# A change to a kernel

A Trainium2 kernel in raw Bass. Each change is traced through the code before it is run; then its result is given, and at the end why.

## The inputs

From the reference program:

~~~python
kernel_name = 'mk_flamingo_gated_d2_seqx_r8_8a50b4'
~~~

The reference program's inputs, by name, type and shape:

~~~text
x: float32 [8, 128, 128]
ctx_1024: float32 [8, 128, 128]
mask_Bx1xSxS2_ik1: int32 [8, 1, 128, 128]
mask_BxS2_if1: int32 [8, 128]
g_xattn: float32 [2]
g_ffn: float32 [2]
L0_xattn_w_out: float32 [128, 128]
L0_xattn_b_out: float32 [128]
L0_ffn_gate_w1: float32 [128, 128]
L0_ffn_gate_b1: float32 [128]
L0_ffn_gate_w2: float32 [8, 128]
L0_ffn_gate_b2: float32 [8]
L0_ffn_W1: float32 [512, 128]
L0_ffn_b1: float32 [512]
L0_ffn_W2: float32 [128, 512]
L0_ffn_b2: float32 [128]
L0_ffn_TW1: float32 [8, 512, 128]
L0_ffn_Tb1: float32 [8, 512]
L0_ffn_TW2: float32 [8, 128, 512]
L0_ffn_Tb2: float32 [8, 128]
L1_xattn_Wq_w: float32 [128, 128]
L1_xattn_Wq_b: float32 [128]
L1_xattn_Wk_w: float32 [128, 128]
L1_xattn_Wk_b: float32 [128]
L1_xattn_Wv_w: float32 [128, 128]
L1_xattn_Wv_b: float32 [128]
L1_ffn_w_router: float32 [16, 128]
L1_ffn_gate_up_proj: float32 [16, 128, 512]
L1_ffn_down_proj: float32 [16, 256, 128]
L1_ffn_w_gate: float32 [256, 128]
L1_ffn_w_up: float32 [256, 128]
L1_ffn_w_down: float32 [128, 256]
~~~

## The kernel

This version passes the check below. Parts that the changes do not touch are left out, as marked.

~~~python
from contextlib import ExitStack
import concourse.bass as bass
from concourse import mybir
ALU = mybir.AluOpType
ACT = mybir.ActivationFunctionType
F32 = mybir.dt.float32
BF16 = mybir.dt.bfloat16
I32 = mybir.dt.int32
U32 = mybir.dt.uint32
X = mybir.AxisListType.X
P = 128
MASKED_L0 = -1.0e22
# ... lines 13 to 17 left out
def flamingo_gated_blocks(nc, a, out):
    B, S, D = a["x"].shape
    HEADS = 16
    HD = D // HEADS
    E0, F0, _ = a["L0_ffn_TW1"].shape
    FC = F0 // P
    RO = P // E0
    E1, _, F1X2 = a["L1_ffn_gate_up_proj"].shape
    F1 = F1X2 // 2
    C1 = F1 // P
    assert S == P and D == P and B == 8 and HD * HEADS == D
    SCALE = float(D) ** -0.5
    HG = 4
    HB = HD + 1
    VAL_STEP = P + HB
    UB = HEADS // HG
    UNITS = UB * B
# ... lines 35 to 40 stand in the diff
    FILLS = REGION * E1 // (P * FILL_ROWS) + 1
    TURNS = 3
    EXPERTS_IN = 2 * E0 + E1 // 2 + E1 // 4
    assert EXTRAS == 8 and E1 == 16
    ctx = ExitStack()
    with ctx:
        def sb(name, shape, dt=F32):
            return ctx.enter_context(nc.sbuf_tensor(name, shape, dt))
        def ps(name, n=1):
            return ctx.enter_context(nc.psum_tensor(name, [P, 512 * n], F32))
        score_banks = [ps(f"bank{i}") for i in range(3)]
# ... lines 52 to 57 stand in the diff
        mask_i = early[:, 0:8, :].bitcast(I32)
        pad_i = early[:, 8:16, :].bitcast(I32)
        w_raw = early[:, 16:35, :]
        mW2T = early[:, 0:32, :].rearrange("p (b c) (q r) -> p b c q r", b=B, r=RO)
# ... lines 62 to 66 left out
        b_out = sb("b_out", [P, D])
        b_v = sb("b_v", [P, D])
        gates = sb("gates", [P, 4])
        tgate = sb("tgate", [P, 4])
# ... lines 71 to 76 left out
        tb2 = sb("tb2", [E0 + 1, D])
        tw1 = sb("tw1", [P, F0 // RO, D])
        tw2 = sb("tw2", [P, D // RO, F0])
        gate_up = sb("gate_up", [P, E1, 2 * F1])
        down = sb("down", [P, E1, C1, D])
        ident = sb("ident", [P, P])
        ident_b = sb("ident_b", [P, P], BF16)
        before = sb("before", [P, P], BF16)
# ... lines 85 to 94 left out
        full_tiles = sb("full_tiles", [P, E1, EXTRAS - 1])
        extra_no = sb("extra_no", [P, EXTRAS])
        extra_base = sb("extra_base", [P, EXTRAS, E1])
        lower = sb("lower", [P, E1, E1])
# ... lines 99 to 103 left out
        kT = sb("kT", [P, B, P])
# ... lines 105 to 149 left out
        count = sb("count", [P, E1])
        over = sb("over", [P, E1, EXTRAS - 1])
        extra = sb("extra", [P, E1])
        tmp_ee = sb("tmp_ee", [P, E1, E1])
        first = sb("first", [P, E1])
        first_rows = sb("first_rows", [P, E1])
        end = sb("end", [P, E1])
        begun = sb("begun", [P, EXTRAS, E1])
        ended = sb("ended", [P, EXTRAS, E1])
        extra_at = sb("extra_at", [P, EXTRAS, E1])
        extra_row = sb("extra_row", [P, EXTRAS])
        extra_row_i = sb("extra_row_i", [P, EXTRAS], I32)
        extra_expert = sb("extra_expert", [P, EXTRAS])
        loop_expert = sb("loop_expert", [P, EXTRAS + 1], I32)
        loops_i = sb("loops_i", [P, 1], I32)
        x_rows = sb("x_rows", [P, B, ROW])
        sharedT = tw1[:, 0:C1 * B, :].rearrange("p (c b) t -> p c b t", b=B)
        silu_sh = [tw1[:, 16 + 4 * i:20 + 4 * i, :].rearrange("p c t -> p (c t)") for i in range(4)]
        tail = tw2[:, :, :].rearrange("p q (c t) -> p (q c) t", t=P)
        xs_T = [tail[:, i, :] for i in range(2)]
# ... lines 170 to 175 stand in the diff
        LOADS = [(0, 2), (2, 5), (5, E1)]
        SHARED = [(0, 0, 2, 3), (1, 0, 5, 0), (0, 1, 6, 7), (1, 1, 1, 4)]
# ... lines 178 to 183 stand in the diff
            bq_scaled wout_scaled x_plus_bout vh_scaled pad_copied pad_made mask_made
            var_ready rstd_ready rstd1_ready xn_written rows_T rows_T_out_v rows_T_out_s
            pre_ready pre_out_v pre_out_s keys_made vals_made
            scores max_made probs_made probs_T probs_T_out heads_out heads_T_out heads_back o_normed o_T o_T_out
            projected x1_made xn2_made xn2_T xn2_T_out gate_hidden gate_summed
            gate_out g_made g_spread g_mixed mb1_made g_rows_made mixed mixed_out hidden gelu_made ffn_out x2_made
# ... lines 190 to 198 stand in the diff
            return v.rearrange("(a d) -> a d", a=1)
        def as_col(v):
            return v.rearrange("(d a) -> d a", a=1)
# ... lines 202 to 218 left out
        PARTS = [(0, 1), (1, 4), (4, 8)]
# ... lines 220 to 251 left out
        def _(sp):
            def load(dst, src, s, **kw):
                sp.dma_start(dst, src, **kw).then_inc(sem[s], 16)
            def load_x(i):
                rows = slice(*PARTS[i])
                load(x[:, rows, :], a["x"][rows].rearrange("b s d -> s b d"), f"x_loaded{i}")
            def load_mask(h):
                rows = slice(4 * h, 4 * h + 4)
# ... lines 260 to 285 left out
            sp.wait_ge(sem["mask_made"], 2)
            load(mask_next[32:P, 4:8, :], mask_b[0:P - 32, 4:8, :], "mask_turned1")
            load(mask_next[0:32, 4:8, :], mask_b[P - 32:P, 4:8, :], "mask_turned1")
            begun = [0]
            def load_in_turn(dst, src):
                turn, n = begun[0] % TURNS, begun[0] // TURNS
                if n:
                    sp.wait_ge(sem[f"in_turn{turn}"], 16 * n)
                load(dst, src, f"in_turn{turn}")
                begun[0] += 1
# ... lines 296 to 299 left out
            for e in range(0, E1, 2):
                load_in_turn(gate_up[:, e:e + 2, :], a["L1_ffn_gate_up_proj"][e:e + 2].rearrange("e h f -> h e f"))
            for e in range(0, E1, 4):
                load_in_turn(down[:, e:e + 4, :, :], a["L1_ffn_down_proj"][e:e + 4].rearrange("e (c f) h -> f e c h", c=C1))
            sp.wait_ge(sem["empty_made"], 3)
            regions = sorted_rows[0:E1 * REGION, :].rearrange("(p t r) d -> p t (r d)", p=P, r=FILL_ROWS)
            for n in range(FILLS - 1):
                load_in_turn(regions[:, n, :], empty_rows[:, :, :].rearrange("p r d -> p (r d)"))
            load_in_turn(sorted_rows[E1 * REGION:E1 * REGION + P, :], empty_rows[:, 0, :])
            sp.wait_ge(sem["rows_sorted"], 16 * B)
            tiles_in = sorted_rows[0:E1 * REGION, :].rearrange("(e t p) d -> t p e d", e=E1, p=P)[0]
# ... lines 311 to 320 stand in the diff
                load(sorted_in[:, E1 + j, :], sorted_rows[bass.ds(row, P), :], "extras_loaded")
            loops = sp.value_load(loops_i[0:1, 0:1], min_val=1, max_val=EXTRAS)
# ... lines 323 to 329 stand in the diff
            def step(i):
                steps[0] += 1
                i.then_inc(sem["pool_step"], 1)
                pool.wait_ge(sem["pool_step"], steps[0])
# ... lines 334 to 389 left out
            pool.tensor_copy(bq_rows[:], b_q[:, 0:1].to_broadcast([P, P])).then_inc(sem["bq_spread"], 1)
# ... lines 391 to 395 left out
            pool.tensor_scalar(w_t[:, WO, :], w_t[:, WO, :], tgate[:, 0:1], None, ALU.mult).then_inc(sem["wout_scaled"], 1)
# ... lines 397 to 417 left out
            pool.memset(loop_expert[:], E1 - 1).then_inc(sem["consts_made"], 1)
            pool.tensor_scalar(pad_f[:], pad_i, 0.0, MASKED_L1, ALU.is_equal, ALU.mult).then_inc(sem["pad_copied"], 1)
# ... lines 420 to 426 left out
            pool.memset(empty_rows[:, :, 0:D], 0.0).then_inc(sem["empty_made"], 1)
            pool.memset(empty_rows[:, :, D + 1:ROW], 0.0).then_inc(sem["empty_made"], 1)
# ... lines 429 to 449 left out
            pool.tensor_scalar(vh[:], vh[:], tgate[:, 1:2], None, ALU.mult).then_inc(sem["vh_scaled"], 1)
# ... lines 451 to 455 left out
            def third_rstd(b):
                pool.wait_ge(sem["var3_ready"], b + 1)
                step(pool.tensor_tensor(var_ln[:, b:b + 1], mv[:, 2, b, 1:2], eps[:], ALU.add))
                pool.tensor_tensor(rstd[:, 2, b:b + 1], var_ln[:, b:b + 1], minus_half[:], ALU.pow
                                   ).then_inc(sem["rstd3_pool"], 1)
            def fourth_norm(b):
                pool.wait_ge(sem["var4_ready"], b + 1)
                step(pool.tensor_tensor(var_ln[:, b:b + 1], mv[:, 3, b, 1:2], eps[:], ALU.add))
                step(pool.tensor_tensor(rstd[:, 3, b:b + 1], var_ln[:, b:b + 1], minus_half[:], ALU.pow))
                pool.tensor_scalar(x_rows[:, b, 0:D], x[:, b, :], mv[:, 3, b, 0:1], rstd[:, 3, b:b + 1],
                                   ALU.subtract, ALU.mult).then_inc(sem["xn4_pool"], 1)
# ... lines 467 to 472 left out
            for b in range(B):
                pool.wait_ge(sem["routed"], 1 if b < 4 else b // 2)
                pool.wait_ge(*xn4_done(b))
                pool.indirect_dma_start(
                    out=sorted_rows, in_=x_rows[:, b, :], in_offset=None,
                    out_offset=bass.IndirectOffsetOnAxis(ap=slot_i[:, b:b + 1].bitcast(U32), axis=0)
                ).then_inc(sem["rows_sorted"], 16)
            def scatter_rows(rows, token, ready, done):
# ... lines 481 to 495 stand in the diff
        def _(act):
            A = nc.scalar.activation
            steps = [0]
            def step(i):
                steps[0] += 1
                i.then_inc(sem["scalar_step"], 1)
                act.wait_ge(sem["scalar_step"], steps[0])
            def inv_std(n, rows, done):
                step(A(var_ln[:, rows], mv[:, n, rows, 1], ACT.Ln, bias=eps[:, 0:1]))
                A(rstd[:, n, rows], var_ln[:, rows], ACT.Exp, scale=-0.5).then_inc(sem[done], 1)
# ... lines 506 to 510 left out
            def empty_group(what, j):
                n, at = group(what, j), GROUPS[group(what, j)][3]
                act.wait_ge(sem["pre_ready"], n + 1)
                if what == "k":
                    act.wait_ge(sem["small_loaded"], 11 * 16)
                    i = A(kT[:, 4 * j:4 * j + 4, :], in_bank(at), ACT.Identity, bias=b_k[:, 0:1])
                elif what == "m":
                    i = A(keys1[:, 4 * j:4 * j + 4, :], in_bank(at), ACT.Copy)
                elif what == "cT":
# ... lines 520 to 542 left out
            def o_T_out(b):
                act.wait_ge(sem["o_T"], b + 1)
                A(oT[:], bank[6][:, 2 * P:3 * P], ACT.Copy).then_inc(sem["o_T_out"], 1)
            def xn2_T_out(b):
                act.wait_ge(sem["xn2_T"], b + 1)
                A(xnT[:, b, :], bank[7][:, 0:P], ACT.Copy).then_inc(sem["xn2_T_out"], 1)
# ... lines 549 to 553 left out
            def heads_out(b):
# ... lines 555 to 557 left out
                A(o_headsT[:], in_bank(5, 2), ACT.Copy).then_inc(sem["heads_T_out"], 1)
            def last_T_out():
                act.wait_ge(sem["probs_T"], UNITS)
                act.wait_ge(sem["heads_out"], UNITS - 4)
                A(probsT[1][:, HG:2 * HG, :], in_bank(4), ACT.Copy).then_inc(sem["last_T_out"], 1)
            for p in range(PAIRS):
# ... lines 564 to 576 left out
                if p == 0:
                    act.wait_ge(sem["gates_loaded"], 32)
                    A(tgate[:], gates[:], ACT.Tanh).then_inc(sem["tanh_made"], 1)
# ... lines 580 to 596 left out
            A(gT[:], bank[5][0:E0, 0:B], ACT.Identity, scale=1.0 / S, bias=b_g2[:, 0:1]).then_inc(sem["g_made"], 1)
# ... lines 598 to 605 left out
            def score_exp(q):
                group = slice(*GROUP[q])
                act.wait_ge(sem["logit_max_made"], q + 1)
                A(score[:, group], logit_max[:, group], ACT.Exp, scale=-1.0).then_inc(sem["exp_made"], 1)
# ... lines 610 to 621 left out
            def p1_T_out(b):
# ... lines 623 to 625 left out
                A(p1T[b % 2][:], bank[6][:, 0:P], ACT.Copy).then_inc(sem["probs1_T_out"], 1)
            def x2_T_out(b):
                act.wait_ge(sem["x2_T"], b + 1)
                A(xnT[:, b, :], bank[2 + b % 2][:, 0:P], ACT.Copy).then_inc(sem["x2_T_out"], 1)
            def x3_T_out(b):
                if b >= B - 2:
                    act.wait_ge(sem["x3_T"], b - B + 3)
                    A(x3T[b % 2][:], bank[2 + b % 2][:, P:2 * P], ACT.Copy).then_inc(sem["x3_T_out"], 1)
            def xn4_T_out(b):
                act.wait_ge(sem["xn4_T"], b + 1)
                A(xnT[:, b, :], bank[7][:, 0:P], ACT.Copy).then_inc(sem["xn4_T_out"], 1)
# ... lines 637 to 684 left out
            def shared_silu(i):
                act.wait_ge(sem["shared_hidden"], 2 * i + 1)
                A(silu_sh[i], bank[SHARED[i][2]][:], ACT.Silu).then_inc(sem["shared_silu"], 1)
            for i in range(4):
                shared_silu(i)
            def tile_T_out(t):
                act.wait_ge(sem["tile_T"], t + 1)
# ... lines 692 to 702 stand in the diff
            tile_T_out(2)
            tile_silu(1)
# ... lines 705 to 711 stand in the diff
            with act.Fori(1, loops + 1) as i:
# ... lines 713 to 724 stand in the diff
            def step(i):
                steps[0] += 1
                i.then_inc(sem["vector_step"], 1)
                v.wait_ge(sem["vector_step"], steps[0])
# ... lines 729 to 731 left out
            def normed(n, b, done):
                v.tensor_scalar(xn[:, b, :], x[:, b, :], mv[:, n, b, 0:1], rstd[:, n, b:b + 1],
                                ALU.subtract, ALU.mult).then_inc(sem[done], 1)
            v.wait_ge(sem["ident_made"], 1)
            step(v.tensor_reduce(head_of[:], ident[:, :].rearrange("p (h d) -> p h d", d=HD), X, ALU.add))
            v.tensor_reduce(quad_of[:], head_of[:, :].rearrange("p (g h) -> p h g", h=HG), X, ALU.add
                            ).then_inc(sem["heads_made"], 1)
            v.tensor_reduce(same_row[:], ident[:, :].rearrange("p (e r) -> p r e", r=RO), X, ALU.add
                            ).then_inc(sem["vector_step"], 1)
            step(v.tensor_copy(spread[:, :].rearrange("p (e r) -> p e r", r=RO),
                               ident[0:E0, 0:E0].unsqueeze(2).to_broadcast([E0, E0, RO])))
            steps[0] += 1
            v.wait_ge(sem["vector_step"], steps[0])
# ... lines 745 to 760 left out
            def empty_group(what, j):
                n, at = group(what, j), GROUPS[group(what, j)][3]
                v.wait_ge(sem["pre_ready"], n + 1)
                rows = slice(4 * j, 4 * j + 4)
# ... lines 765 to 793 left out
            v.tensor_tensor(keys[0], bank[3][:, 0:P].unsqueeze(1).to_broadcast([P, HG, P]),
                            quad_of[:, :].unsqueeze(2).to_broadcast([P, HG, P]), ALU.mult).then_inc(sem["keys_made"], 1)
# ... lines 796 to 812 left out
            def x1(b):
                v.wait_ge(sem["projected"], b + 1)
                v.wait_ge(sem["x_plus_bout"], 1)
                v.tensor_tensor(x[:, b, :], bank[7][:, P:2 * P], x[:, b, :], ALU.add).then_inc(sem["x1_made"], 1)
# ... lines 817 to 826 left out
            for p in range(PAIRS):
                for u in (2 * p, 2 * p + 1):
                    v.wait_ge(sem["scores"], u + 1)
                    v.tensor_reduce(neg_max[:, u, :], in_bank(score_bank(u)), X, ALU.max, negate=True).then_inc(sem["max_made"], 1)
# ... lines 831 to 868 left out
            v.tensor_tensor(g_mix[:], g_col[:, :].unsqueeze(2).to_broadcast([P, B, RO]),
                            same_row[:, :].unsqueeze(1).to_broadcast([P, B, RO]), ALU.mult).then_inc(sem["g_mixed"], 1)
            empty_group("r", 1)
            w1_rows = w_t[:, W1:W1 + FC, :].rearrange("p c (q r) -> p (c q) r", r=RO)
            for m in range(16):
                if m == MB1_AT:
                    v.wait_ge(sem["mb1_out"], 1)
                    v.tensor_tensor(mb1[:], bank[7][:, 0:FC * B].rearrange("p (c b) -> p c b", b=B),
                                    b_1[:, :].unsqueeze(2).to_broadcast([P, FC, B]), ALU.add).then_inc(sem["mb1_made"], 1)
                v.wait_ge(sem["mixed"], m + 1)
                src = bank[3 + m % 4][:, :].rearrange("p (j b r) -> p j b r", b=B, r=RO)
                if m < 8:
                    to = mW1T[:, :, 4 * m:4 * m + 4, :]
                    base = w1_rows[:, 4 * m:4 * m + 4, :]
                else:
                    f, h = divmod(m - 8, 2)
                    to = mW2T[:, :, f, 4 * h:4 * h + 4, :]
                    base = w_t[:, W2 + f, :].rearrange("p (q r) -> p q r", r=RO)[:, 4 * h:4 * h + 4, :]
                v.tensor_tensor(to.rearrange("p b j r -> p j b r"), src, base.unsqueeze(2).to_broadcast([P, 4, B, RO]),
                                ALU.add).then_inc(sem["mixed_out"], 1)
# ... lines 889 to 915 left out
            def route_score(q):
# ... lines 917 to 919 left out
                v.reciprocal(x_rows[:, group, D + 1], score[:, group]).then_inc(sem["vector_step"], 1)
                steps[0] += 1
            def route_slots(q):
# ... lines 923 to 926 left out
                v.scalar_tensor_tensor(out=slot_i[:, group], in0=choice[:, group], scalar=float(REGION), in1=rank[:, group],
                                       op0=ALU.mult, op1=ALU.add).then_inc(sem["routed"], 1)
            def x2(b):
                v.wait_ge(sem["ffn_out"], b + 1)
                v.scalar_tensor_tensor(out=x[:, b, :], in0=bank[b % 2][:, 0:P], scalar=tgate[:, 2:3],
                                       in1=x[:, b, :], op0=ALU.mult, op1=ALU.add).then_inc(sem["x2_made"], 1)
# ... lines 933 to 935 left out
            def scaled_max(b):
# ... lines 937 to 940 left out
                v.tensor_reduce(neg_max1[:, b:b + 1], p1[:, b, :], X, ALU.max, negate=True).then_inc(sem["max1_made"], 1)
# ... lines 942 to 944 left out
            def x3(b):
                v.wait_ge(sem["rden1_made"], b + 1)
                v.wait_ge(sem["attn1"], b + 1)
                v.scalar_tensor_tensor(out=x[:, b, :], in0=bank[6][:, P:2 * P], scalar=rden1[:, b:b + 1],
                                       in1=x[:, b, :], op0=ALU.mult, op1=ALU.add).then_inc(sem["x3_made"], 1)
# ... lines 950 to 952 left out
            def xn4(b):
                if b >= XN4_POOL:
                    v.wait_ge(sem["rstd4_ready"], b + 1 - XN4_POOL)
                    v.tensor_scalar(x_rows[:, b, 0:D], x[:, b, :], mv[:, 3, b, 0:1], rstd[:, 3, b:b + 1],
                                    ALU.subtract, ALU.mult).then_inc(sem["xn4_made"], 1)
# ... lines 958 to 1013 left out
            route_max(2)
            xn4(6)
            route_score(2)
# ... lines 1017 to 1051 stand in the diff
                    step(v.tensor_tensor(over[:], count[:, :].unsqueeze(2).to_broadcast([P, E1, EXTRAS - 1]), full_tiles[:],
                                         ALU.is_ge))
                    step(v.tensor_reduce(extra[:], over[:], X, ALU.add))
                elif n == 1:
                    step(v.tensor_tensor(tmp_ee[:], lower[:], extra[:, :].unsqueeze(1).to_broadcast([P, E1, E1]), ALU.mult))
                elif n == 2:
                    step(v.tensor_reduce(first[:], tmp_ee[:], X, ALU.add))
                elif n == 3:
                    step(v.tensor_tensor(end[:], first[:], extra[:], ALU.add))
                    step(v.tensor_tensor(begun[:], extra_no[:, :].unsqueeze(2).to_broadcast(by_extra),
                                         first[:, :].unsqueeze(1).to_broadcast(by_extra), ALU.is_ge))
                elif n == 4:
                    step(v.tensor_tensor(ended[:], extra_no[:, :].unsqueeze(2).to_broadcast(by_extra),
                                         end[:, :].unsqueeze(1).to_broadcast(by_extra), ALU.is_ge))
                    step(v.tensor_reduce(extra_expert[:], ended[:], X, ALU.add))
                elif n == 5:
                    step(v.tensor_scalar(loop_expert[:, 1:EXTRAS + 1], extra_expert[:], float(E1 - 1), None, ALU.min))
                    step(v.tensor_tensor(begun[:], begun[:], ended[:], ALU.subtract))
                elif n == 6:
                    step(v.scalar_tensor_tensor(out=extra_at[:], in0=first[:, :].unsqueeze(1).to_broadcast(by_extra),
                                                scalar=-float(P), in1=extra_base[:], op0=ALU.mult, op1=ALU.add))
                    step(v.tensor_tensor(extra_at[:], extra_at[:], begun[:], ALU.mult))
                elif n == 7:
                    step(v.tensor_reduce(extra_row[:], extra_at[:], X, ALU.add))
# ... lines 1076 to 1081 stand in the diff
            v.wait_ge(sem["tiles_loaded1"], 16)
            tile_copy(2)
# ... lines 1084 to 1115 stand in the diff
            def transpose(to, rows):
                n = rows.shape[0]
                return pe.transpose(to, rows, ident[0:n, 0:n])
            def col(i, n=1):
                return slice(i * P, (i + n) * P)
            BUSY = {("cT", 0): 6, ("cT", 1): 1, ("xn", 0): 3}
            def keep_busy(n):
                for _ in range(n):
                    mm(bank[2][:, 0:P], ident[:], ident[:], start=True, stop=True)
            def run_group(what, j):
                n, (_, _, _, at, e) = group(what, j), GROUPS[group(what, j)]
# ... lines 1127 to 1135 left out
                to = bank[at]
                if what == "cT":
                    pe.wait_ge(sem[f"c_loaded{j}"], 16)
                    for m, b in enumerate(range(*PARTS[j])):
                        i = transpose(to[:, col(m)], c[:, b, :])
# ... lines 1141 to 1179 left out
            def scores(p):
# ... lines 1181 to 1187 left out
                for u in (2 * p, 2 * p + 1):
# ... lines 1189 to 1194 left out
                    for j in range(4):
                        to = slice(32 * j, 32 * j + 32)
# ... lines 1197 to 1200 left out
                for u in (2 * p, 2 * p + 1):
                    rows = slice(32 * (u % UB), 32 * (u % UB) + 32)
# ... lines 1203 to 1245 left out
            def project(b):
# ... lines 1247 to 1252 left out
                mm(bank[7][:, col(1)], oT[:], w_t[:, WO, :], start=True, stop=True).then_inc(sem["projected"], 1)
            def gate(b):
                pe.wait_ge(sem["xn2_T_out"], b + 1)
                mm(bank[7][:, col(1)], w_t[:, GW1, :], xnT[:, b, :], start=True, stop=True).then_inc(sem["gate_hidden"], 1)
# ... lines 1257 to 1307 left out
            mm(bank[5][0:E0, 0:B], gate2T[:], h_sum[:], start=True, stop=True).then_inc(sem["gate_out"], 1)
# ... lines 1309 to 1344 left out
            def ranks(q):
# ... lines 1346 to 1351 left out
                for b in range(hi - 1):
                    first = max(b + 1 - lo, 0)
# ... lines 1354 to 1365 left out
            def shared_first(k):
                for w, to, half in FIRST_HALF[k:k + 1]:
                    if half == 0:
                        pe.wait_ge(*((sem["x3_T_out"], to - 1) if to in (2, 3) else (sem["max1_made"], B) if to == 5 else (sem["routed"], 1)))
                        pe.wait_ge(sem["xn4_T_out"], 4)
                    i = shared_half(w, 0, to, half)
                    if half == 1:
                        i.then_inc(sem["shared_hidden"], 1)
            def shared_part(w, h, to):
                mm(bank[to][:], w_t[:, w, :], xnT[:, 4 * h:4 * h + 4, :], start=True, stop=True
                   ).then_inc(sem["shared_hidden"], 1)
            def ffn(b):
# ... lines 1378 to 1383 left out
                mm(o, g_rows[:, b, :], tb2[:], start=False, stop=True).then_inc(sem["ffn_out"], 1)
# ... lines 1385 to 1389 left out
            def scores1(b):
# ... lines 1391 to 1393 left out
                mm(bank[4 + b % 2][:, 0:P], xnT[:, b, :], keys1[:, b, :], start=True, stop=True).then_inc(sem["scores1"], 1)
# ... lines 1395 to 1404 left out
            def attn(b):
                pe.wait_ge(sem["probs1_T_out"], b + 1)
                mm(bank[6][:, col(1)], p1T[b % 2][:], vh[:, b, :], start=True, stop=True).then_inc(sem["attn1"], 1)
            def xn4_T(b):
# ... lines 1409 to 1411 left out
                transpose(bank[7][:, 0:P], x_rows[:, b, 0:D]).then_inc(sem["xn4_T"], 1)
            def logits(b):
                q = 0 if b < 4 else b // 2 - 1
                lo, hi = GROUP[q]
                if q < 2:
                    pe.wait_ge(sem["xn4_T_out"], b + 1)
                    rows = xnT[:, b, :]
                else:
                    pe.wait_ge(sem["x3_T_out"], b - B + 3)
                    rows = x3T[b % 2][:]
# ... lines 1422 to 1502 left out
            pe.wait_ge(sem["counted"], 1)
            shared_part(WU + 1, 1, 4)
            def shared_down(h):
                pe.wait_ge(sem["shared_act"], 2 * h + 2)
                for b in range(4 * h, 4 * h + 4):
# ... lines 1508 to 1510 left out
                    n.then_inc(sem["shared_out"], 1)
            shared_down(0)
            shared_down(1)
            pe.wait_ge(sem["acc_made"], 4)
# ... lines 1515 to 1517 left out
            pe.wait_ge(sem["acc_made"], B)
            def tile_transpose(t):
                pe.wait_ge(sem["tile_copied"], t + 1)
                transpose(bank[t % 2][:, 0:P], xs_in[t % 2][:]).then_inc(sem["tile_T"], 1)
            def tile_hidden(t):
                pe.wait_ge(sem["tile_T_out"], t + 1)
                for at, half, done in ((2, 0, "tile_gate"), (4, F1, "tile_up")):
                    for f in range(C1):
                        n = mm(bank[at + t % 2][:, col(f)], gate_up[:, t, half + f * P:half + f * P + P], xs_T[t % 2],
                               start=True, stop=True)
                    n.then_inc(sem[done], 1)
            def tile_down(t):
                pe.wait_ge(sem["tile_act"], t + 1)
                if t >= 2:
                    pe.wait_ge(sem["y_ready"], t - 1)
                for f in range(C1):
                    n = mm(bank[6 + t % 2][:, 0:P], act_T[t % 2][:, f, :], down[:, t, f, :], start=(f == 0), stop=(f == C1 - 1))
                n.then_inc(sem["tile_y"], 1)
# ... lines 1536 to 1538 left out
            tile_transpose(2)
            tile_hidden(1)
            for t in range(FIXED):
# ... lines 1542 to 1569 stand in the diff
        'L1_xattn_Wk_w', 'L1_xattn_Wk_b', 'L1_xattn_Wv_w', 'L1_xattn_Wv_b', 'L1_ffn_w_router', 'L1_ffn_gate_up_proj',
        'L1_ffn_down_proj', 'L1_ffn_w_gate', 'L1_ffn_w_up', 'L1_ffn_w_down']
def kernel(**inputs):
    import numpy as _np
# ... lines 1574 to 1578 left out
    for name in _INS:
        arr = _np.ascontiguousarray(inputs[name])
        arrays[f"in_{name}"] = arr
        args[name] = nc.dram_tensor(f"in_{name}", arr.shape, _mybir.dt.from_np(arr.dtype), kind="ExternalInput").ap()
    out = nc.dram_tensor("out_x", inputs["x"].shape, _mybir.dt.float32, kind="ExternalOutput").ap()
# ... lines 1584 to 1586 left out
~~~

## The check

Each version is built for the chip and then run in the instruction-level simulator with its race detector on. The run must end, and the outputs must be finite and agree with the reference within bounds. A version can fail by a data race, a semaphore race, a deadlock, NaN or inf, wrong values, a read of memory that it has not written, or a refusal by the build. The simulator fills memory that was never written with NaN and refuses most reads of bytes that still belong to an earlier tile. The race detector takes semaphore waits and drains, with what follows from them, as order. Queue order serves between TensorE's matmuls and transposes, except in the row-tile case below; on another engine it does not order a compute instruction's write after an earlier compute instruction's read, whatever the distance. It also counts as data races, when nothing orders them, two engines on one PSUM bank and 32-partition quadrant, reads included; two matmuls from different row tiles of one tiling mode into one bank and quadrant; and two Pool instructions in which different Q7 cores both read or both write the same 16 partitions, the cores being counted from each operand's start partition. A wait on an engine's compute instruction covers its earlier compute instructions. Most reads of SBUF or PSUM bytes last written under another tensor's name are refused, padding included.

## Change 1, to the kernel above

~~~diff
--- before.py
+++ after.py
@@ -35,6 +35,7 @@
     REGION = B * S
     RSTD3_POOL, XN4_POOL = 0, 5
     FIXED = E1 - 1
+    LOOPS_AT = FIXED - 4
     EXTRAS = B * S // P
     ROW = D + 2
     FILL_ROWS = 8
@@ -52,6 +53,7 @@
         pair_T = ps("pair_T", 2)
         bank = score_banks + [pair_T[:, 0:512], pair_T[:, 512:1024]] + [ps(f"bank{i}") for i in range(5, 8)]
         sorted_rows = nc.dram_tensor("sorted_rows", (E1 * REGION + P, ROW), F32, kind="Internal").ap()
+        y_tok = nc.dram_tensor("y_tok", (B * S, D), F32, kind="Internal").ap()
         x = sb("x", [P, B, D])
         c = sb("c", [P, B, D])
         early = sb("early", [P, 35, P])
@@ -170,6 +172,7 @@
         silu_g = [tail[:, 2 + 2 * i:4 + 2 * i, :].rearrange("p c t -> p (c t)") for i in range(2)]
         act_T = [tail[:, 6 + 2 * i:8 + 2 * i, :] for i in range(2)]
         w_tile = tail[:, 10:14, :]
+        down_tile = tail[:, 14 + E1:16 + E1, :]
         y_out = [tail[:, 14 + i, :] for i in range(E1)]
         TILES = E1 + EXTRAS
         sorted_in = early[:, :, :].rearrange("p c t -> p (c t)")[:, 0:TILES * ROW].rearrange("p (t r) -> p t r", r=ROW)
@@ -178,6 +181,9 @@
         SHARED_OUT = (2, 3, 5, 0, 6, 7, 1, 4)
         xs_in = [sb(f"xs_in{i}", [P, D]) for i in range(2)]
         token_x = sb("token_x", [P, 1], I32)
+        y_back = kT
+        y_by_row = y_tok.rearrange("(b s) d -> s b d", b=B)
+        out_by_row = out.rearrange("b s d -> s b d")
         names = """gates_loaded x_loaded0 x_loaded1 x_loaded2 c_loaded0 c_loaded1 c_loaded2 mask_loaded0 mask_loaded1 mask_turned0 mask_turned1 w_loaded small_loaded in_turn0 in_turn1 in_turn2
             vector_step scalar_step pool_step
             ident_made consts_bf16 consts_made eps_made empty_made heads_made spread_made tanh_made
@@ -190,9 +196,9 @@
             var3_ready rstd3_ready rstd3_pool x2_T x2_T_out wq_centred last_T_out mb1_out router_centred bq_spread scores1 max1_made probs1 rden1_made probs1_T probs1_T_out
             attn1 x3_made var4_ready rstd4_ready xn4_made xn4_pool x3_T x3_T_out xn4_T xn4_T_out
             logits logit_max_made exp_made one_hot_made ranks routed counted loops_made rows_sorted
-            shared_hidden shared_silu shared_act shared_out acc_made acc_out
-            tiles_loaded0 tiles_loaded1 tiles_loaded2 extras_loaded tile_copied w_copied tile_T tile_T_out tile_gate tile_up tile_silu tile_act
-            tile_y y_ready scatter_begun all_scattered x_scattered y_scattered""".split()
+            shared_hidden shared_silu shared_act shared_out acc_made
+            tiles_loaded0 tiles_loaded1 tiles_loaded2 extras_loaded tile_copied w_copied down_copied tile_T tile_T_out tile_gate tile_up tile_silu tile_act
+            tile_y y_ready scatter_begun all_scattered y_loaded0 y_loaded1 y_loaded2 y_loaded3 out_made out_stored x_scattered y_scattered""".split()
         sem = {n: ctx.enter_context(nc.semaphore(n)) for n in names}
         block = ctx.enter_context(nc.Block())
         def as_row(v):
@@ -311,10 +317,6 @@
             for i in range(len(LOADS)):
                 lo, hi = LOADS[i]
                 load(sorted_in[:, lo:hi, :], tiles_in[:, lo:hi, :], f"tiles_loaded{i}")
-            out_rows = out.rearrange("b s d -> s b d")
-            for h in range(2):
-                sp.wait_ge(sem["acc_made"], 4 * h + 4)
-                load(out_rows[:, 4 * h:4 * h + 4, :], x[:, 4 * h:4 * h + 4, :], "acc_out")
             sp.wait_ge(sem["loops_made"], 1)
             for j in range(EXTRAS):
                 row = sp.value_load(extra_row_i[0:1, j:j + 1], min_val=0, max_val=E1 * REGION)
@@ -323,7 +325,12 @@
             sp.wait_ge(sem["y_scattered"], 16 * FIXED)
             sp.wait_ge(sem["x_scattered"], 16 * loops)
             sp.sem_inc(sem["all_scattered"], 1)
-            sp.wait_ge(sem["acc_out"], 32)
+            for n in (0, 2):
+                load(y_back[:, 2 * n:2 * n + 2, :], y_by_row[:, 2 * n:2 * n + 2, :], f"y_loaded{n}")
+            for n in (0, 2):
+                sp.wait_ge(sem["out_made"], n + 1)
+                load(out_by_row[:, 2 * n:2 * n + 2, :], y_back[:, 2 * n:2 * n + 2, :], "out_stored")
+            sp.wait_ge(sem["out_stored"], 64)
         @block.gpsimd
         def _(pool):
             steps = [0]
@@ -481,15 +488,14 @@
                 pool.wait_ge(sem["y_ready"], ready)
                 pool.sem_inc(sem["scatter_begun"], 1)
                 pool.indirect_dma_start(
-                    out=out.rearrange("b s d -> (b s) d"), in_=rows, in_offset=None, bounds_check=B * S - 1,
-                    oob_is_err=False, compute_op=ALU.add,
+                    out=y_tok, in_=rows, in_offset=None, bounds_check=B * S - 1, oob_is_err=False,
                     out_offset=bass.IndirectOffsetOnAxis(ap=token.bitcast(U32), axis=0)
                 ).then_inc(done, 16)
-            pool.wait_ge(sem["acc_out"], 32)
             for t in range(FIXED):
                 scatter_rows(y_out[t], sorted_in[:, t, D:D + 1], t + 1, sem["y_scattered"])
-            pool.wait_ge(sem["loops_made"], 1)
-            loops = pool.value_load(loops_i[0:1, 0:1], min_val=1, max_val=EXTRAS)
+                if t == LOOPS_AT:
+                    pool.wait_ge(sem["loops_made"], 1)
+                    loops = pool.value_load(loops_i[0:1, 0:1], min_val=1, max_val=EXTRAS)
             with pool.Fori(1, loops + 1) as i:
                 scatter_rows(y_out[FIXED], token_x[:, 0:1], FIXED + i, sem["x_scattered"])
         @block.scalar
@@ -692,11 +698,13 @@
                 A(xs_T[t % 2], bank[t % 2][:, 0:P], ACT.Copy).then_inc(sem["tile_T_out"], 1)
             def w_copy(e):
                 A(w_tile.rearrange("p c f -> p (c f)"), e, ACT.Copy).then_inc(sem["w_copied"], 1)
+            def down_copy(e):
+                A(down_tile.rearrange("p c d -> p (c d)"), e, ACT.Copy).then_inc(sem["down_copied"], 1)
             def tile_silu(t):
                 act.wait_ge(sem["tile_gate"], t + 1)
                 A(silu_g[t % 2], bank[2 + t % 2][:, 0:F1], ACT.Silu).then_inc(sem["tile_silu"], 1)
             wait_in_turn(act, EXPERTS_IN)
-            w_copy(gate_up[:, FIXED, :])
+            down_copy(down[:, FIXED, :, :].rearrange("p c d -> p (c d)"))
             tile_T_out(0)
             tile_T_out(1)
             tile_silu(0)
@@ -705,7 +713,7 @@
             for t in range(FIXED):
                 if t + 3 <= FIXED:
                     tile_T_out(t + 3)
-                if t + 2 < FIXED:
+                if t + 2 <= FIXED:
                     tile_silu(t + 2)
             act.wait_ge(sem["loops_made"], 1)
             loops = act.value_load(loops_i[0:1, 0:1], min_val=1, max_val=EXTRAS)
@@ -713,12 +721,19 @@
                 _, e = nc.values_load_multi_w_load_instructions(
                     loop_expert[0:1, bass.ds(i, 1)], engines=(mybir.EngineType.Activation,), min_val=0, max_val=E1 - 1,
                     skip_runtime_bounds_check_because="a count, and clamped to the last expert where it is computed")
-                act.wait_ge(sem["tile_gate"], FIXED + i)
-                A(silu_g[1], bank[3][:, 0:F1], ACT.Silu).then_inc(sem["tile_silu"], 1)
                 act.wait_ge(sem["tile_up"], FIXED + i)
                 w_copy(gate_up[:, bass.ds(e[0], 1), :].rearrange("p a f -> p (a f)"))
                 act.wait_ge(sem["tile_T"], FIXED + 1 + i)
                 A(xs_T[1], bank[1][:, 0:P], ACT.Copy).then_inc(sem["tile_T_out"], 1)
+                down_copy(down[:, bass.ds(e[0], 1), :, :].rearrange("p a c d -> p (a c d)"))
+                act.wait_ge(sem["tile_gate"], FIXED + 1 + i)
+                A(silu_g[1], bank[3][:, 0:F1], ACT.Silu).then_inc(sem["tile_silu"], 1)
+            act.wait_ge(sem["all_scattered"], 1)
+            for n in (1, 3):
+                act.dma_start(y_back[:, 2 * n:2 * n + 2, :], y_by_row[:, 2 * n:2 * n + 2, :]).then_inc(sem[f"y_loaded{n}"], 16)
+            for n in (1, 3):
+                act.wait_ge(sem["out_made"], n + 1)
+                act.dma_start(out_by_row[:, 2 * n:2 * n + 2, :], y_back[:, 2 * n:2 * n + 2, :]).then_inc(sem["out_stored"], 16)
         @block.vector
         def _(v):
             steps = [0]
@@ -1017,35 +1032,6 @@
             route_slots(2)
             xn4(7)
             v.tensor_copy(count[:], bank[ROUTE[2]][:, 128:128 + E1]).then_inc(sem["counted"], 1)
-            def shared_act(i):
-                f, h, gate_bank, up_bank = SHARED[i]
-                v.wait_ge(sem["shared_hidden"], 2 * i + 2)
-                v.wait_ge(sem["shared_silu"], i + 1)
-                v.tensor_tensor(sharedT[:, f, 4 * h:4 * h + 4, :].rearrange("p b t -> p (b t)"),
-                                bank[up_bank][:], silu_sh[i], ALU.mult).then_inc(sem["shared_act"], 1)
-            def add_shared(b):
-                v.wait_ge(sem["shared_out"], b + 1)
-                v.scalar_tensor_tensor(out=x[:, b, :], in0=bank[SHARED_OUT[b]][:, 0:P],
-                                       scalar=tgate[:, 3:4], in1=x[:, b, :], op0=ALU.mult, op1=ALU.add
-                                       ).then_inc(sem["acc_made"], 1)
-            for i in range(4):
-                shared_act(i)
-            for b in range(B):
-                add_shared(b)
-            def tile_copy(t):
-                if t >= 2:
-                    v.wait_ge(sem["tile_T"], t - 1)
-                v.tensor_scalar(xs_in[t % 2][:], sorted_in[:, t, 0:D], sorted_in[:, t, D + 1:D + 2], None, ALU.mult
-                                ).then_inc(sem["tile_copied"], 1)
-            def tile_act(t):
-                v.wait_ge(sem["tile_silu"], t + 1)
-                v.wait_ge(sem["tile_up"], t + 1)
-                v.tensor_tensor(act_T[t % 2].rearrange("p c t -> p (c t)"), bank[4 + t % 2][:, 0:F1], silu_g[t % 2],
-                                ALU.mult).then_inc(sem["tile_act"], 1)
-            def y_scaled(t):
-                v.wait_ge(sem["tile_y"], t + 1)
-                v.tensor_scalar(y_out[t], bank[6 + t % 2][:, 0:P], tgate[:, 3:4], None, ALU.mult
-                                ).then_inc(sem["y_ready"], 1)
             by_extra = [P, EXTRAS, E1]
             def extra_tiles(n):
                 if n == 0:
@@ -1076,6 +1062,37 @@
                     step(v.tensor_scalar(extra_row_i[:], extra_row[:], float(E1 * REGION), None, ALU.add))
                 elif n == 8:
                     v.tensor_scalar(loops_i[:], end[:, E1 - 1:E1], 1.0, None, ALU.add).then_inc(sem["loops_made"], 1)
+            for n in range(3):
+                extra_tiles(n)
+            def shared_act(i):
+                f, h, gate_bank, up_bank = SHARED[i]
+                v.wait_ge(sem["shared_hidden"], 2 * i + 2)
+                v.wait_ge(sem["shared_silu"], i + 1)
+                v.tensor_tensor(sharedT[:, f, 4 * h:4 * h + 4, :].rearrange("p b t -> p (b t)"),
+                                bank[up_bank][:], silu_sh[i], ALU.mult).then_inc(sem["shared_act"], 1)
+            def add_shared(b):
+                v.wait_ge(sem["shared_out"], b + 1)
+                v.scalar_tensor_tensor(out=x[:, b, :], in0=bank[SHARED_OUT[b]][:, 0:P],
+                                       scalar=tgate[:, 3:4], in1=x[:, b, :], op0=ALU.mult, op1=ALU.add
+                                       ).then_inc(sem["acc_made"], 1)
+            for i in range(4):
+                shared_act(i)
+            for b in range(B):
+                add_shared(b)
+            def tile_copy(t):
+                if t >= 2:
+                    v.wait_ge(sem["tile_T"], t - 1)
+                v.tensor_scalar(xs_in[t % 2][:], sorted_in[:, t, 0:D], sorted_in[:, t, D + 1:D + 2], None, ALU.mult
+                                ).then_inc(sem["tile_copied"], 1)
+            def tile_act(t):
+                v.wait_ge(sem["tile_silu"], t + 1)
+                v.wait_ge(sem["tile_up"], t + 1)
+                v.tensor_tensor(act_T[t % 2].rearrange("p c t -> p (c t)"), bank[4 + t % 2][:, 0:F1], silu_g[t % 2],
+                                ALU.mult).then_inc(sem["tile_act"], 1)
+            def y_scaled(t):
+                v.wait_ge(sem["tile_y"], t + 1)
+                v.tensor_scalar(y_out[t], bank[6 + t % 2][:, 0:P], tgate[:, 3:4], None, ALU.mult
+                                ).then_inc(sem["y_ready"], 1)
             v.wait_ge(sem["tiles_loaded0"], 16)
             tile_copy(0)
             tile_copy(1)
@@ -1084,32 +1101,37 @@
             tile_act(0)
             tile_copy(3)
             for t in range(FIXED):
-                if t + 1 < FIXED:
-                    tile_act(t + 1)
+                tile_act(t + 1)
                 if t == 1:
                     v.wait_ge(sem["tiles_loaded2"], 16)
                 if t + 4 <= FIXED:
                     tile_copy(t + 4)
                 y_scaled(t)
-                extra_tiles(t)
-            v.wait_ge(sem["loops_made"], 1)
-            v.wait_ge(sem["extras_loaded"], 16 * EXTRAS)
-            loops = v.value_load(loops_i[0:1, 0:1], min_val=1, max_val=EXTRAS)
+                if t + 3 <= 8:
+                    extra_tiles(t + 3)
+                if t == LOOPS_AT:
+                    v.wait_ge(sem["loops_made"], 1)
+                    loops = v.value_load(loops_i[0:1, 0:1], min_val=1, max_val=EXTRAS)
             with v.Fori(1, loops + 1) as i:
-                v.wait_ge(sem["tile_silu"], FIXED + i)
-                v.wait_ge(sem["tile_up"], FIXED + i)
-                v.tensor_tensor(act_T[1].rearrange("p c t -> p (c t)"), bank[5][:, 0:F1], silu_g[1], ALU.mult
-                                ).then_inc(sem["tile_act"], 1)
                 v.tensor_copy(token_x[:], sorted_in[:, bass.ds(i + (FIXED - 1), 1), D:D + 1].rearrange("p a d -> p (a d)"
                                                                                                    ).bitcast(I32)
                               ).then_inc(sem["vector_step"], 1)
                 v.wait_ge(sem["tile_y"], FIXED + i)
                 v.tensor_scalar(y_out[FIXED], bank[7][:, 0:P], tgate[:, 3:4], None, ALU.mult).then_inc(sem["y_ready"], 1)
+                v.wait_ge(sem["extras_loaded"], 16 * EXTRAS)
                 v.tensor_tensor(xs_in[1][:], sorted_in[:, bass.ds(i + FIXED, 1), 0:D].rearrange("p a d -> p (a d)"),
                                 sorted_in[:, bass.ds(i + FIXED, 1), D + 1:D + 2].rearrange("p a d -> p (a d)"
                                                                                            ).to_broadcast([P, D]), ALU.mult
                                 ).then_inc(sem["tile_copied"], 1)
+                v.wait_ge(sem["tile_silu"], FIXED + 1 + i)
+                v.wait_ge(sem["tile_up"], FIXED + 1 + i)
+                v.tensor_tensor(act_T[1].rearrange("p c t -> p (c t)"), bank[5][:, 0:F1], silu_g[1], ALU.mult
+                                ).then_inc(sem["tile_act"], 1)
                 v.wait_ge(sem["x_scattered"], 16 * i)
+            for n in range(4):
+                v.wait_ge(sem[f"y_loaded{n}"], 16)
+                v.tensor_tensor(y_back[:, 2 * n:2 * n + 2, :], x[:, 2 * n:2 * n + 2, :], y_back[:, 2 * n:2 * n + 2, :], ALU.add
+                                ).then_inc(sem["out_made"], 1)
         @block.tensor
         def _(pe):
             mm = pe.matmul
@@ -1542,28 +1564,26 @@
                 tile_down(t)
                 if t + 3 <= FIXED:
                     tile_transpose(t + 3)
-                if t + 2 < FIXED:
+                if t + 2 <= FIXED:
                     tile_hidden(t + 2)
-            pe.wait_ge(sem["loops_made"], 1)
-            loops = pe.value_load(loops_i[0:1, 0:1], min_val=1, max_val=EXTRAS)
+                if t == LOOPS_AT:
+                    pe.wait_ge(sem["loops_made"], 1)
+                    loops = pe.value_load(loops_i[0:1, 0:1], min_val=1, max_val=EXTRAS)
             with pe.Fori(1, loops + 1) as i:
-                _, e = nc.values_load_multi_w_load_instructions(
-                    loop_expert[0:1, bass.ds(i - 1, 1)], engines=(mybir.EngineType.PE,), min_val=0, max_val=E1 - 1,
-                    skip_runtime_bounds_check_because="a count, and clamped to the last expert where it is computed")
-                pe.wait_ge(sem["tile_T_out"], FIXED + i)
+                pe.wait_ge(sem["tile_act"], FIXED + i)
+                pe.wait_ge(sem["y_ready"], FIXED - 1 + i)
+                pe.wait_ge(sem["down_copied"], i)
+                for f in range(C1):
+                    n = mm(bank[7][:, 0:P], act_T[1][:, f, :], down_tile[:, f, :], start=(f == 0), stop=(f == C1 - 1))
+                n.then_inc(sem["tile_y"], 1)
+                pe.wait_ge(sem["tile_copied"], FIXED + 1 + i)
+                transpose(bank[1][:, 0:P], xs_in[1][:]).then_inc(sem["tile_T"], 1)
+                pe.wait_ge(sem["tile_T_out"], FIXED + 1 + i)
                 pe.wait_ge(sem["w_copied"], i)
                 for at, half, done in ((3, 0, "tile_gate"), (5, C1, "tile_up")):
                     for f in range(C1):
                         n = mm(bank[at][:, col(f)], w_tile[:, half + f, :], xs_T[1], start=True, stop=True)
                     n.then_inc(sem[done], 1)
-                pe.wait_ge(sem["tile_act"], FIXED + i)
-                pe.wait_ge(sem["y_ready"], FIXED - 1 + i)
-                for f in range(C1):
-                    n = mm(bank[7][:, 0:P], act_T[1][:, f, :], down[:, bass.ds(e[0], 1), f, :].rearrange("p a h -> p (a h)"),
-                           start=(f == 0), stop=(f == C1 - 1))
-                n.then_inc(sem["tile_y"], 1)
-                pe.wait_ge(sem["tile_copied"], FIXED + 1 + i)
-                transpose(bank[1][:, 0:P], xs_in[1][:]).then_inc(sem["tile_T"], 1)
 _INS = ['x', 'ctx_1024', 'mask_Bx1xSxS2_ik1', 'mask_BxS2_if1', 'g_xattn', 'g_ffn', 'L0_xattn_w_out', 'L0_xattn_b_out',
         'L0_ffn_gate_w1', 'L0_ffn_gate_b1', 'L0_ffn_gate_w2', 'L0_ffn_gate_b2', 'L0_ffn_W1', 'L0_ffn_b1', 'L0_ffn_W2',
         'L0_ffn_b2', 'L0_ffn_TW1', 'L0_ffn_Tb1', 'L0_ffn_TW2', 'L0_ffn_Tb2', 'L1_xattn_Wq_w', 'L1_xattn_Wq_b',
~~~

### Trace

1. The hunks in order.
 - `LOOPS_AT = FIXED - 4` = 11, with FIXED = 15.
 - New DRAM `y_tok` (1024, 128).
 - New `down_tile = tail[:, 30:32, :]`.
 - `y_back = kT`, plus row views of `y_tok` and `out`.
 - Semaphores: `acc_out` goes; `down_copied`, `y_loaded0..3`, `out_made` and `out_stored` come.
 - SP: the early store of `x` to `out` goes; two loads and two stores of `y_back` come.
 - Pool: scatters become plain writes to `y_tok`; the loop count is read at t = 11.
 - Scalar: `down_copy` replaces the first `w_copy`; `tile_silu(15)` is hoisted; the loop is rotated; loads and stores 1 and 3 are added.
 - Vector: `extra_tiles` starts earlier, `tile_act(15)` is hoisted, the loop is rotated, and final adds are appended.
 - TensorE: `tile_hidden(15)` is hoisted; the loop starts with the down matmul.

2. `tail` is `tw2` viewed [P, D//RO * F0/P, P]. Are there 32 slots? B = 8 and `mW2T` takes `early[:, 0:32]`; `y_out` already used slots 14..29 (E1 = 16). RO = P // E0, and `tw2` is [P, D/RO, F0]. `mW2T` has dims b, c, q, r with b*c*q*r = 32*128, and indices `divmod(m - 8, 2)` give f up to 3, so FC = 4, F0 = 512, and q = 8 (`4 * h + 4` with h up to 1), so RO = 16. Thus D // RO = 8 and 8 x 4 = 32 slots. Slots 30:32 exist. C1 = 2, since `silu_g` spans two slots for `F1` and `w_tile` has four slots for 2*F1. `down_copy` writes 256 columns from a 256-column source. The shapes agree.

3. Does the write of `down_tile` reach bytes of `tw2` still being read? `w_copy` wrote slots 10:14 of the same tensor at the same place before. The tw2 readers are layer-0 mixing on TensorE, and `wait_in_turn(act, EXPERTS_IN)` follows four waited `shared_silu`, whose `shared_hidden` increments come from later TensorE instructions. A wait on an engine's compute instruction covers its earlier compute instructions, so the write is ordered after the reads.

4. The `y_back = kT` name: `kT` was written by `empty_group("k", ...)` on Scalar and Vector and is read by TensorE to build layer 1's keys and scores. SP loads into it after `y_scattered` and `x_scattered`, far later through Vector and TensorE, so its readers are ordered before. The same tensor name keeps the bytes legal. `kT` is [P, 8, P] = B x D, matching `x`.

5. Does `y_tok` get every row written before the load? Each token's slot in `sorted_rows` carries its token number in column D. Each token occurs in one expert, as one `choice` and one `rank` are used, so one plain write per token replaces one accumulate. Empty rows carry a token number out of bounds: a left-out line fills column D of `empty_rows`, and `bounds_check=B * S - 1` drops it. If it held 0, a plain write of zero rows would not be harmless. The `memset` calls fill `0:D` and `D + 1:ROW` separately from column D, so column D gets a different value, and `oob_is_err=False` has use only if that value is out of range. Rows landing in an extra tile: extra tile j starts at expert*REGION + P*k, and covers the rest. Unused extras have `extra_row_i = E1 * REGION`, the empty page, also column D empty. So each token is written once, provided the fixed tiles, y_out[15] and the extras cover all experts.

6. Coverage: Pool scatters t = 0..14, then i = 1..loops with `token_x`. Iteration i = 1 on Vector copies the token of `sorted_in[:, i + 14]` = tile 15 and scales `y_out[15]`. loops = extras + 1. With 0 extras, i = 1 handles tile 15 only. With k extras, i = 2 handles tile 16 = extra 0. So the old order (old loop did the same index) holds.

7. Does the scatter race with another scatter in `y_tok`? Plain writes to different rows run unordered. Formerly accumulates ran with the same lack of waits, to the same row set per DMA. A static detector could take the whole of `y_tok` per DMA, but the previous form had an equal footprint over `out`, and accumulates unordered would be the harsher case. With concrete indices, rows are distinct. Duplicates of the dropped rows write nothing.

8. Rotated loop, TensorE. Before it: `tile_hidden(13 + 2 = 15)` runs at t = 13, needing `tile_T_out` 16 and reading `gate_up[:, 15]`. `tile_hidden(15)` writes banks 3 and 5. Is bank 3 free? Its previous reader is `tile_silu(13)`, and bank 5's is `tile_act(13)`. `tile_down(13)` just before waited `tile_act` >= 14; `tile_act(13)` waited `tile_silu` 14. Both closed. At t = 12 `tile_transpose(15)` writes bank 1, whose reader was `tile_T_out(13)`, waited by `tile_hidden(13)` at t = 11. Its `tile_copied` 16 wait needs `tile_copy(15)`, at Vector t = 11. Closed.

9. Iteration i = 1 on TensorE: waits `tile_act` 16, which Vector gives from `tile_act(15)` at t = 14. `y_ready` >= 15: bank 7's last reader is `y_scaled(13)`, the 14th; satisfied. `down_copied` 1 is from the preloop copy. `tile_y` becomes 16. Then `tile_copied` >= 17, transpose to bank 1 (its last reader, `tile_T_out(15)`, was waited by `tile_hidden(15)`), `tile_T` 17; waits `tile_T_out` 17 and `w_copied` 1; writes banks 3 and 5, whose readers `tile_silu(15)` and `tile_act(15)` precede `tile_act` 16. `tile_gate`, `tile_up` become 17.

10. Scalar i = 1: waits `tile_up` 16, so xs_T and `w_tile` readers are done (at i = 2, `tile_up` 17 covers the i = 1 reads of `w_tile`). It writes `w_tile`, giving 1. `tile_T` 17, then xs_T[1] written: its reader `tile_hidden(15)` precedes. `down_copy` writes `down_tile` after `tile_T` 17, which follows the i = 1 down matmul on TensorE, so covered. Expert index is `loop_expert[0, i]`: column i = 1 is extra 0's, matching tile 16. `down_copied` 2 feeds iteration 2. Then `tile_gate` 17; silu writes `silu_g[1]`, read by `tile_act(15)`, which precedes `tile_act` 16, waited by TensorE before. Closed.

11. Vector i = 1: writes `token_x` with no reader outstanding (`x_scattered` 16*(i-1) waited at the end of the previous trip). `tile_y` 16; `y_out[15]` written; `y_ready` 16, Pool waits FIXED + i = 16. `token_x` precedes on Vector. `extras_loaded` 128. `xs_in[1]` write: its prior reader, `tile_transpose(15)`, precedes `tile_y` 16. For the last trip, `sorted_in[:, i + 15]` with i = 9 gives 24, and TILES = 24, so index 24 would exceed. loops is bounded by `max_val=EXTRAS` = 8: 8 + 15 = 23, in range. Then `tile_silu` 17, `tile_up` 17, `tile_act` 17: `act_T[1]`'s reader is the i = 1 down matmul, covered by `tile_y` 16. On the last trip the leftover work is consumed by nobody. On `loop_expert` at i = 8, width is 9: in range.

12. Does a semaphore lag across engines? Pool's loop count at t = 11: `loops_made` comes from `extra_tiles(8)` at Vector t = 5, and no wait cycle forms. SP's extras load waits `loops_made` too. TensorE reads at t = 11 after `tile_hidden(13)`. Vector's `extra_tiles(0..2)` now run before `shared_act`, on its own data: `count` was written by the Vector copy carrying `counted` rather than `vector_step`. Does anything wait on that before `extra_tiles(0)` reads `count`? Lines 1046 to 1051 begin the `n == 0` arm; the shown arm starts `if n == 0:` followed directly by `step(v.tensor_tensor(over[:], count[:, :]...`. The diff hunk `@@ -1017` continues `by_extra`, `def extra_tiles(n)`, `if n == 0:`, and the next hunk begins at 1076; the printed kernel resumes at 1052 with the second line region.

13. The line between is decisive. Old hunk 1017 has 35 lines, 1017 to 1051, ending with `by_extra`, `def extra_tiles(n):` and `if n == 0:` at 1051. Line 1052 is then the `over` instruction, so no wait stands inside the arm. Before the change `shared_act(0)`, `add_shared` and others stood between: their waits on `shared_hidden` reached TensorE's `pe.wait_ge(sem["counted"], 1)` before `shared_part(WU + 1, 1, 4)`, and so ordered `count`. Now `v.tensor_copy(count[:], ...).then_inc(sem["counted"], 1)` is followed at once by the read of `count`.

14. Does anything else order it? The first `step` waits `vector_step`, but after issuing the read. The Trainium skill's VectorE page says the pipeline DRAIN does not make a same-engine read-after-write safe without a semaphore. The check takes only waits and drains as order for non-TensorE engines. `count` is 16 elements, written and read back to back.

15. The end: SP loads quarters 0 and 2 after both scatter waits; Scalar loads 1 and 3 after `all_scattered`. `out_made` is one Vector counter, waited in order n + 1. Stores total 4 x 16 = 64. Sound. `out` is written once.

16. Ranking: the adjacent unordered write and read of `count` on Vector is met on every schedule, before the tile phase. The rotated loop and the `y_tok` scatters close by the lines above. The forecast is a data race on `count`.

Verdict before the run: it fails with a data race (chance of passing: 8 in 100).

### Result

The version failed with a data race.

~~~text
RaceCondition: Single-core race (core 0)
READ(count) without proper synchronization with prior op WRITE(count) which is DVE instruction #275, but this READ is only synchronized with DVE instructions through #272.
Prior Instruction I-1850 : DVE TensorCopy out=[dt.float32@count_set:[[16, 128], [1, 16]]] in=[dt.float32@pair_T_set+640:[[1024, 128], [1, 16]]]  update:S[counted]++1
Current Instruction I-1851 : DVE TensorTensor out=[dt.float32@over_set:[[112, 128], [1, 112]]] in=[dt.float32@count_set:[[16, 128], [1, 16], [0, 7]], dt.float32@full_tiles_set:[[112, 128], [1, 112]]] op=AluOpType.is_ge  update:S[vector_step]++1
~~~

## Trying a fix

Steps 12 to 14 found this fault. WRITE(count), DVE instruction #275 or I-1850, increments `counted`; I-1851 reads `count` while ordered only through #272. Vector must wait for `counted` to reach 1 before `extra_tiles(0)`; that wait keeps the three early parts where the change put them.

~~~diff
--- before.py
+++ after.py
@@ -1063,4 +1063,5 @@
                 elif n == 8:
                     v.tensor_scalar(loops_i[:], end[:, E1 - 1:E1], 1.0, None, ALU.add).then_inc(sem["loops_made"], 1)
+            v.wait_ge(sem["counted"], 1)
             for n in range(3):
                 extra_tiles(n)
~~~

The copy into `count` is the instruction that increments `counted`, so a wait for 1 orders the read after the write. It depends only on earlier Vector work and cannot close a cycle; TensorE's own wait on the same count is unaffected. Later parts of `extra_tiles` use `step`. The remaining risk is a second fault that the first hid: the plain scatters into `y_tok`, the rotated loop or the final adds. Their visible waits appear complete. Chance of passing: 85 in 100.

The patched version passed the check.

The run confirms that the added wait cures the fault; the patched version was not run on a chip. It gives up only Vector's freedom to issue the first read before the copy has completed, and keeps all three parts ahead of `shared_act`. "Later parts of `extra_tiles` use `step`" fails for part 8, which carries `.then_inc(sem["loops_made"], 1)` and is waited for at `LOOPS_AT`. The scatters and rotated loops passed together, and no run tested them alone.

## Why change 1 failed

The deciding rule is the check's: only waits and drains order a Vector read after a Vector write. The Trainium skill's VectorE page reports stale reads measured on trn2 with no semaphore between consecutive ops, so a chip can read stale counts and misplace extra tiles. Before the change, `shared_act(3)` and `add_shared` stood in front of the read, and their waits led back to the copy through TensorE.

The trace in hindsight. The forecast of a data race on `count` was right, and steps 12 to 14 decided it.

Step 13 reaches the right conclusion but names the old waits wrongly. `add_shared` waits on `shared_out`, not `shared_hidden`, and `shared_act(0)` waits for `shared_hidden` 2 and `shared_silu` 1, neither of which needs the `shared_part` issued behind TensorE's wait. The first waits that lead back to `counted` are those of `shared_act(3)`, for `shared_hidden` 8, and of `add_shared`.

Step 12 also gives lines 1046 to 1051 to the `n == 0` arm. By step 13's count only `if n == 0:` at 1051 belongs to it; the others end `y_scaled` and hold `by_extra` and `def extra_tiles(n):`.

Step 5's out-of-range value in column D and its extra-tile start rest on left-out lines. Step 3's tw2 readers and step 4's `kT` readers also rest partly on such lines. Step 7 supposes how DMA footprints are judged. The patched version keeps those scatters and passes, so in the simulator they give right values and no race.

To carry over. When a block of Vector work is moved earlier, list the waits it used to stand behind, and check that its first read of a value written by the same engine still follows, after the write, a drain, a wait on that writer's own semaphore, or a wait that leads back to it.
